# A change to a kernel

A Trainium2 kernel in Tile. Each change is traced through the code before it is run; then its result is given, and at the end why.

## The inputs

From the reference program:

~~~python
kernel_name = 'mk_adj_preln_d1_adj_256_f98fdc'
def setup_inputs(seed: int = 0):
    np.random.seed(seed)
    _w = jnp.asarray
    def _rec_inputs():
        import jax
        import jax.numpy as jnp
        _gk = jax.random.key(seed)
        x = -0.0005207 + 1.001 * jax.random.normal(jax.random.fold_in(_gk, 1), (3327, 256), jnp.float32)
        _a = jax.random.bernoulli(jax.random.fold_in(_gk, 2), 0.00120228, (3327, 3327))
        _a = jnp.logical_or(_a, jnp.eye(3327, dtype=bool))
        _af = _a.astype(jnp.float32)
        _af = _af * jax.random.uniform(jax.random.fold_in(_gk, 3), (3327, 3327), jnp.float32, 0.05, 1)
        adj = _af
        return x, adj
    x, adj = _rec_inputs()
    def _L0_gnn_setup():
        import jax, jax.numpy as jnp
        import numpy as np
        D_IN = 256
        D_ATTN = 64
        STEPS = 2
        TOP_P = 0.9
        TAU = 1.0
        LN_EPS = 1e-05
        N_NODES = 8192
        def _top_p_attention(X, W1, W2, W3):
            q = X @ W1.T @ W2.T
            k = X @ W3.T
            logits = q @ k.T / TAU
            probs = jax.nn.softmax(logits, axis=-1)
            idx = jnp.argsort(-probs, axis=-1)
            sp = jnp.take_along_axis(probs, idx, axis=-1)
            cs = jnp.cumsum(sp, axis=-1)
            keep_sorted = cs - sp < TOP_P
            rows = jnp.arange(probs.shape[0])[:, None]
            mask = jnp.zeros(probs.shape, dtype=bool).at[rows, idx].set(keep_sorted)
            A = probs * mask
            return A / jnp.maximum(A.sum(-1, keepdims=True), 1e-12)
        key = jax.random.key(seed)
        ks = jax.random.split(key, 8)
        N, d, da, steps = (N_NODES, D_IN, D_ATTN, STEPS)
        X = jax.random.normal(ks[0], (N, d), dtype=jnp.float32)
        S = jax.random.uniform(ks[1], (N, N), dtype=jnp.float32)
        W1 = jax.random.normal(ks[2], (da, d), dtype=jnp.float32) / np.sqrt(d)
        W2 = jax.random.normal(ks[3], (da, da), dtype=jnp.float32) / np.sqrt(da)
        W3 = jax.random.normal(ks[4], (da, d), dtype=jnp.float32) / np.sqrt(d)
        U1 = jax.random.normal(ks[5], (steps, d, d), dtype=jnp.float32) / np.sqrt(d)
        U2 = jax.random.normal(ks[6], (steps, d, d), dtype=jnp.float32) / np.sqrt(d)
        ln_g = jnp.ones((d,), dtype=jnp.float32)
        ln_b = jnp.zeros((d,), dtype=jnp.float32)
        return {'X': X, 'S': S, 'W1': W1, 'W2': W2, 'W3': W3, 'U1': U1, 'U2': U2, 'ln_g': ln_g, 'ln_b': ln_b}
    _L0_gnn_all = _L0_gnn_setup()
    _L0_gnn_in = {k: v for k, v in _L0_gnn_all.items() if k in ('W1', 'W2', 'W3', 'U1', 'U2', 'ln_g', 'ln_b', )}
    del _L0_gnn_all
    return {
        "x": x,
        "adj": adj,
        "L0_gnn_W1": _L0_gnn_in["W1"],
        "L0_gnn_W2": _L0_gnn_in["W2"],
        "L0_gnn_W3": _L0_gnn_in["W3"],
        "L0_gnn_U1": _L0_gnn_in["U1"],
        "L0_gnn_U2": _L0_gnn_in["U2"],
        "L0_gnn_ln_g": _L0_gnn_in["ln_g"],
        "L0_gnn_ln_b": _L0_gnn_in["ln_b"],
    }
~~~

## The kernel

This version passes the check below. Parts that the changes do not touch are left out, as marked.

~~~python
import math
from contextlib import ExitStack
import concourse.bass as bass
import concourse.tile as tile
from concourse import mybir
from concourse.masks import make_identity
from concourse._compat import with_exitstack
F32 = mybir.dt.float32
I32 = mybir.dt.int32
I16 = mybir.dt.int16
U8 = mybir.dt.uint8
AF = mybir.ActivationFunctionType
ALU = mybir.AluOpType
AX = mybir.AxisListType
PSUM = bass.MemoryType.PSUM
P = 128
N = 3327
D = 256
DA = 64
NT = (N + P - 1) // P
# ... lines 21 to 42 left out
):
    nc = tc.nc
    const = ctx.enter_context(tc.tile_pool(name="const", bufs=1))
    nodes = ctx.enter_context(tc.tile_pool(name="nodes", bufs=1))
    epool = ctx.enter_context(tc.tile_pool(name="e", bufs=4))
    scan = ctx.enter_context(tc.tile_pool(name="scan", bufs=1))
    adjp = ctx.enter_context(tc.tile_pool(name="adjp", bufs=2))
    tpool = ctx.enter_context(tc.tile_pool(name="tpool", bufs=2))
    row = ctx.enter_context(tc.tile_pool(name="row", bufs=2))
    small = ctx.enter_context(tc.tile_pool(name="small", bufs=4))
    ps_l = ctx.enter_context(tc.tile_pool(name="ps_l", bufs=2, space=PSUM))
    ps_t = ctx.enter_context(tc.tile_pool(name="ps_t", bufs=2, space=PSUM))
    ps_a = ctx.enter_context(tc.tile_pool(name="ps_a", bufs=1, space=PSUM))
    ps_r = ctx.enter_context(tc.tile_pool(name="ps_r", bufs=1, space=PSUM))
    ps_m = ctx.enter_context(tc.tile_pool(name="ps_m", bufs=2, space=PSUM))
# ... lines 58 to 97 left out
    def transposed(rows):
# ... lines 99 to 101 left out
        xT = row.tile([P, ND, P], F32, tag="xT", name="xT", bufs=4)
        nc.scalar.copy(xT, pt[:, :ND, :])
        return xT
    def weights(xa, t, z):
        xT = transposed(xa[:, t, :D])
# ... lines 107 to 109 left out
        q1 = row.tile([DA, P], F32, tag="q1", name="q1")
        nc.scalar.copy(q1, pq[:DA, :P])
        pq2 = ps_m.tile([P, D], F32, tag="pm", name="pq2")
        nc.tensor.matmul(pq2[:DA, :P], w2, q1, start=True, stop=True)
        qT = row.tile([DA, P], F32, tag="qT", name="qT")
        nc.scalar.copy(qT, pq2[:DA, :P])
        e = epool.tile([P, NP], F32, tag="e", name="e")
        for j in range(0, NP, 512):
# ... lines 118 to 120 left out
            nc.scalar.copy(e[:, j : j + w], pl[:, :w])
# ... lines 122 to 173 left out
    def attend(e, xa, dst):
        pa = ps_a.tile([P, D + 1], F32, tag="pa", name="pa")
        for j0 in range(0, NT, 4):
# ... lines 177 to 181 left out
            nc.scalar.copy(eT[:, :w, :], pt[:, :w, :])
            for j in range(w):
                nc.tensor.matmul(pa, eT[:, j, :], xa[:, j0 + j, :],
                                 start=j0 + j == 0, stop=j0 + j == NT - 1)
        ra = small.tile([P, 1], F32, tag="ra", name="ra")
        nc.vector.reciprocal(ra, pa[:, D : D + 1])
        nc.scalar.mul(dst, pa[:, :D], ra)
    def diffuse(xf, t, w, dst):
        pr = ps_r.tile([P, D + 1], F32, tag="pr", name="pr")
        half = NT // 2
        for h in range(2):
            at = adjp.tile([P, half, P], F32, tag="at", name="at")
            nc.sync.dma_start(at, adj[t, :, h * half : (h + 1) * half, :])
            for j in range(half):
                jj = h * half + j
                nc.tensor.matmul(pr[:, :w], at[:, j, :], xf[:, jj, :w],
                                 start=jj == 0, stop=jj == NT - 1)
        if w > D:
            rs = small.tile([P, 1], F32, tag="rs", name="rs")
            nc.vector.tensor_scalar(rs, pr[:, D : D + 1], 1.0, None, ALU.add)
            nc.vector.reciprocal(rrs[:, t : t + 1], rs)
        nc.vector.tensor_tensor(dst, pr[:, :D], xf[:, t, :D], ALU.add)
        nc.gpsimd.tensor_scalar(dst, dst, rrs[:, t : t + 1], None, ALU.mult)
# ... lines 205 to 208 left out
    def finish(t, xf2, xa2):
# ... lines 210 to 215 left out
        pz = ps_m.tile([P, D], F32, tag="pm", name="pz")
        for i, (xT, u, n) in enumerate(parts):
            for c in range(ND):
                nc.tensor.matmul(pz, xT[:, c, :], u[:, n, c, :],
                                 start=i == 0 and c == 0, stop=i == 3 and c == ND - 1)
        y = row.tile([P, D], F32, tag="y", name="y")
        nc.vector.tensor_tensor(y, pz, x0[:, t, :D], ALU.add)
        xr = row.tile([P, D], F32, tag="xr", name="xr")
# ... lines 224 to 232 left out
    for step in range(2):
        xa = (x0, xa1)[step]
        xf = (x0, xf1)[step]
        for t in range(NT):
            xT = transposed(xa[:, t, :D])
# ... lines 238 to 241 left out
            nc.scalar.copy(kT[:, t * P : (t + 1) * P], pk[:DA, :P])
        def start(g):
            z = small.tile([P, 2], F32, tag="z", name="z")
            return z, [weights(xa, t, z[:, i : i + 1]) for i, t in enumerate(groups[g])]
        ready = start(0)
        for g, ts in enumerate(groups):
# ... lines 248 to 251 left out
            for t in ts:
                if step == 0:
                    diffuse(xf, t, D + 1, xf1[:, t, :])
                else:
                    xf2s.append(row.tile([P, D], F32, tag="xf2", name="xf2"))
                    diffuse(xf, t, D, xf2s[-1])
            nucleus(es, z)
            for i, t in enumerate(ts):
                if step == 0:
                    attend(es[i], xa, xa1[:, t, :D])
                else:
                    xa2 = row.tile([P, D], F32, tag="xa2", name="xa2")
                    attend(es[i], xa, xa2)
                    finish(t, xf2s[i], xa2)
import itertools
# ... lines 267 to 273 left out
TOPK = 8 * max(ROUNDS)
# ... lines 275 to 291 left out
def guess_graph_layer(ctx, tc, x, adj, w1t, w2t, w3t, u1t, u2t, ln_g, ln_b, out, flag):
    nc = tc.nc
    const = ctx.enter_context(tc.tile_pool(name="const", bufs=1))
    nodes = ctx.enter_context(tc.tile_pool(name="nodes", bufs=1))
    scan = ctx.enter_context(tc.tile_pool(name="scan", bufs=1))
    adjp = ctx.enter_context(tc.tile_pool(name="adjp", bufs=3))
    tpool = ctx.enter_context(tc.tile_pool(name="tpool", bufs=3))
    row = ctx.enter_context(tc.tile_pool(name="row", bufs=1))
    dram = ctx.enter_context(tc.tile_pool(name="dram", bufs=1, space=bass.MemoryType.DRAM))
    small = ctx.enter_context(tc.tile_pool(name="small", bufs=4))
    ps_l = ctx.enter_context(tc.tile_pool(name="ps_l", bufs=2, space=PSUM))
    ps_t = ctx.enter_context(tc.tile_pool(name="ps_t", bufs=2, space=PSUM))
    ps_a = ctx.enter_context(tc.tile_pool(name="ps_a", bufs=1, space=PSUM))
    ps_r = ctx.enter_context(tc.tile_pool(name="ps_r", bufs=1, space=PSUM))
    V, G, S, PE = nc.vector, nc.gpsimd, nc.scalar, nc.tensor
    rows_of = lambda t: min(P, N - t * P)
    valid = lambda t: 0 <= t < NT
    S.preload_act_table_set("natural_log_exp_and_others")
    x0 = nodes.tile([P, NT, D], F32, tag="x0", name="x0")
    xw = nodes.tile([P, NT, D], F32, tag="xw", name="xw")
    both = nodes.tile([P, 2, HALF, P], F32, tag="both", name="both")
    after = nodes.tile([P, HALF, P], F32, tag="after", name="after")
# ... lines 314 to 357 left out
    gsum = const.tile([DA, DA + 1], F32, tag="gsum", name="gsum")
    G.memset(gsum, 0.0)
# ... lines 360 to 381 left out
    bb = const.tile([P, TOPK + 1], F32, tag="bb", name="bb")
    G.memset(bb[:, 0:1], 0.0)
# ... lines 384 to 395 left out
    def transposed(rows, pt=None, xT=None):
# ... lines 397 to 402 left out
        S.copy(xT, pt[:, :ND, :])
        return xT
    def prep(xT, t):
        j, h = divmod(t, 2)
        pk = ps_t.tile([P, 4, P], F32, tag="pt", name="pk")
        for c in range(ND):
            PE.matmul(pk[:, 0, :], wk[:, c, h * DA : h * DA + P], xT[:, c, :], start=c == 0, stop=c == ND - 1)
        if t in COUNTED:
            for c in range(ND):
                PE.matmul(pk[:, 1, :DA], xT[:, c, :], wk[:, c, :DA], start=c == 0, stop=c == ND - 1)
        kp = (low, high)[h]
        kr = krs[:, t // 2 % 2, :]
        if t in COUNTED:
            S.copy(kr[:, :DA], pk[:, 1, :DA])
        S.copy(after[kp, j, :], pk[kp, 0, :])
        S.copy(query_of(t), pk[query_at(t), 0, :])
        if t not in COUNTED:
            return
        yield
        pg = ps_t.tile([P, 4, P], F32, tag="pt", name="pg")
        PE.matmul(pg[:DA, 0, : DA + 1], kr[:, :DA], kr, start=True, stop=True)
        gt = small.tile([DA, DA + 1], F32, tag="gt", name="gt", bufs=2)
        S.copy(gt, pg[:DA, 0, : DA + 1])
        G.tensor_tensor(gsum, gsum, gt, ALU.add)
    def moments(step, gram):
        gs = small.tile([DA, DA + 1], F32, tag="gs", name="gs", bufs=1)
        n = sum(rows_of(t) for t in COUNTED)
        V.tensor_scalar(gs, gram, 1.0 / n, None, ALU.mult)
        pq = ps_t.tile([P, 4, P], F32, tag="pt", name="pq")
        PE.matmul(pq[:, 0, : DA + 1], w2x[:DA, :], gs, start=True, stop=True)
        V.tensor_copy(qm[:, step, :DA], w2d[:, :DA])
        V.tensor_copy(qm[:, step, DA : DA + 1], pq[:, 0, DA : DA + 1])
        V.tensor_copy(qm[:, step, DA + 1 : 2 * DA + 1], pq[:, 0, :DA])
        V.tensor_scalar(qm[:, step, 2 * DA + 1 :], pq[:, 0, DA : DA + 1], -1.0, None, ALU.mult)
    def project(step, t, queries=True, law=True):
        qp = query_at(t)
        pq = ps_t.tile([P, 4, P], F32, tag="pt", name="pq")
        pm = pq[:, 1:3, :].rearrange("p a b -> p (a b)")[:, : 2 * DA + 2]
        qT = ms = None
        if queries:
            PE.matmul(pq[:, 0, :], w2d[qp, :], query_of(t), start=True, stop=True)
        if law:
            PE.matmul(pm, query_of(t), qm[qp, step, :], start=True, stop=True)
        if queries:
            qT = tpool.tile([P, P], F32, tag="qT", name="qT", bufs=3)
            S.copy(qT, pq[:, 0, :])
        if not law:
            return qT, ms
        mq = small.tile([P, 2 * DA + 2], F32, tag="mq", name="mq", bufs=2)
        S.copy(mq, pm)
        yield
        ms = small.tile([P, 9], F32, tag="ms", name="ms")
        col = lambda k: ms[:, k : k + 1]
        V.scalar_tensor_tensor(mq[:, : DA + 1], mq[:, : DA + 1], 1.0, mq[:, DA + 1 :], ALU.mult, ALU.mult,
                               accum_out=col(1))
        minus = mq[:, 2 * DA + 1 :]
        G.tensor_tensor(col(2), col(1), half[:, 1:2], ALU.pow)
        G.tensor_scalar(ms[:, 3:7], of_s, col(2), 1.0e-4, ALU.mult, ALU.add)
        G.tensor_scalar(col(7), col(1), 0.5, minus, ALU.mult, ALU.subtract)
        G.tensor_scalar(col(7), col(7), 0.25, LNY - 0.25 * math.log(0.1 / N), ALU.mult, ALU.add)
        G.tensor_scalar(col(8), col(1), minus, col(4), ALU.subtract, ALU.add)
        return qT, col
    def laws(ts):
        at = lambda k, a, b: law[:, k, a:b]
        few_of = [ts[h::2][n : n + 3] for n in range(0, len(ts), 3) for h in range(2)]
        for few in filter(len, few_of):
            pq = ps_t.tile([P, 4, P], F32, tag="pt", name="pq")
            pm = pq.rearrange("p a b -> p (a b)")[:, : 3 * (2 * DA + 2)].rearrange("p (t n) -> p t n", t=3)
            for k, t in enumerate(few):
                PE.matmul(pm[:, k, :], query_of(t), qm[query_at(t), 1, :], start=True, stop=True)
            wide = scan.tile([P, NP], F32, tag="w", name="wide")
            mq = wide[:, : 3 * (2 * DA + 2)].rearrange("p (t n) -> p t n", t=3)
            V.tensor_copy(mq[:, : len(few)], pm[:, : len(few)])
            V.tensor_copy(law[:, 2, few[0] : few[-1] + 1 : 2], mq[:, : len(few), DA])
            for k, t in enumerate(few):
                V.scalar_tensor_tensor(mq[:, k, : DA + 1], mq[:, k, : DA + 1], 1.0, mq[:, k, DA + 1 :],
                                       ALU.mult, ALU.mult, accum_out=at(1, t, t + 1))
            yield
        a, b = ts[0], ts[-1] + 1
        s, var, m = (at(k, a, b) for k in range(3))
        S.activation(s, var, AF.Ln, bias=con(7))
        S.activation(s, s, AF.Exp, scale=0.5)
        for k, c in ((3, SQG[0]), (4, SQG[2]), (5, -SQK[0]), (6, -SQK[2])):
            G.tensor_scalar(at(k, a, b), s, c, 1.0e-4, ALU.mult, ALU.add)
        G.tensor_tensor(at(4, a, b), at(4, a, b), var, ALU.add)
        G.tensor_tensor(at(4, a, b), at(4, a, b), m, ALU.add)
        G.tensor_scalar(m, m, 0.25, LNY - 0.25 * math.log(0.1 / N), ALU.mult, ALU.add)
        G.tensor_scalar(var, var, 0.125, None, ALU.mult)
        G.tensor_tensor(var, var, m, ALU.add)
    def law_of(t):
        return lambda k: law[:, {7: 1, 8: 4}.get(k, k), t : t + 1]
    def weights(step, t, live, known=True):
        r = dict(Z=rec[:, step, 3, t : t + 1])
        qT, r["ms"] = yield from project(step, t, law=known and not step)
        if known and step:
            r["ms"] = law_of(t)
        yield
        r["ms"] = r["ms"] or early.get(t)
        r["e"] = e = es[(2, 3, 0, 1, 4, 5)[t % 6] if step else t % 4]
        r["za"] = za = small.tile([P, CUT + 1], F32, tag="za", name="za")
        live[step, t] = r
        w = HALF * P
        wd = w // CUT
        for n in range(CUT):
# ... lines 507 to 513 left out
            if n < CUT - 1:
                S.activation(e.rearrange("p (a n) -> p a n", a=2)[:, :, c : c + wd], pl[:, :, :wd],
                             AF.Exp, accum_out=za[:, n : n + 1])
                yield
# ... lines 518 to 521 left out
    def guessed(r, g):
        r["col"] = col = lambda k: g[:, k : k + 1]
        ms = r["ms"]
        S.activation(r["za"], r["za"], AF.Copy, accum_out=r["Z"])
        S.activation(col(0), r["Z"], AF.Ln)
        S.activation(col(2), col(0), AF.Relu, scale=-0.25, bias=ms(7))
        S.activation(col(2), col(2), AF.Exp, scale=-1.0, bias=con(6))
        S.activation(col(3), col(2), AF.Square, bias=con(3))
        S.activation(col(9), col(3), AF.Exp, scale=ms(3), bias=ms(8))
# ... lines 531 to 535 left out
        S.activation(ja, e, f, bias=guess, scale=sign, accum_out=total)
    def measured_once(r):
        e, ms = r["e"], r["ms"]
        col = guessed(r, small.tile([P, 17], F32, tag="g", name="g"))
        S.activation(col(4), col(2), AF.Square, bias=con(4))
        S.activation(col(11), col(4), AF.Identity, scale=ms(5), bias=ms(6))
        S.activation(col(1), col(0), AF.Exp, scale=-1.0, bias=con(5))
# ... lines 543 to 546 left out
        yield
        oa = small.tile([P, 3], F32, tag="oa", name="oa")
        through(e, AF.Relu, col(9), -1.0, oa[:, 0:1])
        yield
        through(e, AF.Sign, col(9), -1.0, oa[:, 1:2])
        yield
        S.activation(col(3), oa[:, 0:1], AF.Identity, scale=-1.0, bias=col(8))
        S.activation(col(4), oa[:, 1:2], AF.Relu, scale=col(7), bias=col(3))
        S.activation(col(6), col(4), AF.Ln, scale=col(1), bias=con(2))
        S.activation(col(3), col(4), AF.Square, scale=col(1), bias=con(1))
        S.activation(col(3), col(3), AF.Ln, scale=0.5, bias=col(10))
        S.activation(col(3), col(3), AF.Identity, scale=-1.0, bias=col(6))
        S.activation(col(3), col(3), AF.Exp, scale=col(11))
        yield
# ... lines 561 to 565 left out
    def measured_twice(r):
        e, ms = r["e"], r["ms"]
        col = guessed(r, small.tile([P, 18], F32, tag="g", name="g"))
        S.activation(col(1), col(0), AF.Exp, scale=-1.0, bias=con(5))
        S.activation(col(11), col(2), AF.Square, bias=con(4))
        G.tensor_scalar(col(11), col(11), ms(5), ms(6), ALU.mult, ALU.add)
        G.tensor_scalar(col(5), col(1), OFFSET[1], None, ALU.mult)
        yield
        oa = small.tile([P, 3], F32, tag="oa", name="oa")
        through(e, AF.Relu, col(9), -1.0, oa[:, 0:1])
        yield
        through(e, AF.Sign, col(9), -1.0, oa[:, 1:2])
        yield
        V.tensor_scalar(col(3), oa[:, 1:2], float(NP), col(9), ALU.add, ALU.mult)
        V.tensor_scalar(col(4), col(3), 0.5, oa[:, 0:1], ALU.mult, ALU.subtract)
        S.activation(col(6), col(4), AF.Ln, scale=col(1), bias=con(2))
        S.activation(col(6), col(6), AF.Exp, scale=col(11))
        S.activation(col(13), col(6), AF.Copy, scale=col(9))
# ... lines 584 to 586 left out
        yield
        through(e, AF.Sign, col(13), -1.0, oa[:, 2:3])
        yield
# ... lines 590 to 594 left out
        S.activation(col(2), d1, AF.Abs, scale=col(1), bias=con(1))
        S.activation(col(2), col(2), AF.Ln, scale=0.2, bias=col(10))
        S.activation(col(3), d1, AF.Ln, scale=col(1), bias=con(2))
        S.activation(col(2), col(2), AF.Identity, scale=-1.0, bias=col(3))
# ... lines 599 to 602 left out
        yield
        S.activation(col(3), col(2), AF.Exp, scale=col(11))
        yield
# ... lines 606 to 609 left out
    def settle(step, t, r):
        e, col, Z = r["e"], r["col"], r["Z"]
        n = 8 * ROUNDS[step]
        d2 = small.tile([P, 1], F32, tag="d2", name="d2")
        need = small.tile([P, 1], F32, tag="need", name="need")
        w = scan.tile([P, NP], F32, tag="w", name="w")
        V.scalar_tensor_tensor(w, e, col(16), e, ALU.is_lt, ALU.mult, accum_out=d2)
        V.tensor_scalar(need, Z, -0.1, d2, ALU.mult, ALU.add)
        yield
        cand = small.tile([P, NSEG * 8], F32, tag="cand", name="cand", bufs=1)
        for s in range(NSEG):
            V.max(cand[:, 8 * s : 8 * s + 8], w[:, s * SEG : min(NP, (s + 1) * SEG)])
            if s in (NSEG // 2 - 1, NSEG - 1):
                yield
        at = lambda k: rec[:, step, k, t : t + 1]
        V.tensor_reduce(at(0), cand.rearrange("p (s k) -> p s k", k=8)[:, :, 7], AX.X, ALU.max)
        for k in range(ROUNDS[step]):
            b8 = bb[:, 1 + 8 * k : 9 + 8 * k]
            V.max(b8, cand)
            if k < ROUNDS[step] - 1:
                V.match_replace(cand, b8, cand, 0.0)
            if k == 2:
                yield
        b = bb[:, 1 : n + 1]
        cum = small.tile([P, TOPK], F32, tag="cum", name="cum", bufs=1)
        V.tensor_tensor_scan(cum[:, :n], bb[:, :n], bb[:, :n], 0.0, ALU.add, ALU.max)
        dr = small.tile([P, TOPK], F32, tag="dr", name="dr", bufs=1)
        V.tensor_scalar(dr[:, :n], cum[:, :n], need, None, ALU.is_ge)
        V.scalar_tensor_tensor(cum[:, :n], dr[:, :n], BIG, b, ALU.mult, ALU.add)
        V.tensor_reduce(at(1), cum[:, :n], AX.X, ALU.min)
        yield
        r["ra"] = ra = small.tile([P, 1], F32, tag="ra", name="ra")
        if t in (0, NT - 1):
            rb = small.tile([P, 1], F32, tag="rb", name="rb", bufs=1)
            for a, b_, r_ in ((0, FIRST, ra), (FIRST, NP, rb)):
                V.scalar_tensor_tensor(e[:, a:b_], e[:, a:b_], at(1), e[:, a:b_], ALU.is_ge, ALU.mult, accum_out=r_)
            V.tensor_tensor(ra, ra, rb, ALU.add)
        else:
            V.scalar_tensor_tensor(e, e, at(1), e, ALU.is_ge, ALU.mult, accum_out=ra)
        V.reciprocal(ra, ra)
        yield
        V.tensor_tensor(cum[:, :n], dr[:, :n], b, ALU.mult)
        V.tensor_reduce(at(2), cum[:, :n], AX.X, ALU.max)
    def prove(step):
        v8, t, tn, Z = (rec[:, step, k, :] for k in range(4))
        ok = small.tile([P, NT], F32, tag="cum", name="ok", bufs=1)
        o2 = small.tile([P, NT], F32, tag="dr", name="o2", bufs=1)
        V.tensor_tensor(ok, v8, t, ALU.is_lt)
        V.tensor_tensor(o2, tn, t, ALU.is_lt)
        V.tensor_tensor(ok, ok, o2, ALU.mult)
        for a, c, op in ((tn, 0.0, ALU.is_gt), (t, 0.5 * BIG, ALU.is_lt),
                         (Z, 1.0e-30, ALU.is_gt), (Z, BIG, ALU.is_lt)):
            V.scalar_tensor_tensor(ok, a, c, ok, op, ALU.mult)
        V.tensor_scalar(ok, ok, 0.5, None, ALU.is_lt)
        n = N - (NT - 1) * P
        f = small.tile([P, 1], F32, tag="f", name="f")
        V.tensor_reduce(f, ok[:, : NT - 1], AX.X, ALU.add)
        V.tensor_tensor(fl, fl, f, ALU.add)
        V.tensor_tensor(fl[:n], fl[:n], ok[:n, NT - 1 :], ALU.add)
        if step == 0:
            V.tensor_scalar(ok, lists[:, :, LIST - 1], 0.0, None, ALU.is_gt)
            V.tensor_tensor(o2, lists[:, :, LIST], over, ALU.add)
            V.scalar_tensor_tensor(ok, o2, float(P), ok, ALU.is_gt, ALU.add)
            V.tensor_reduce(f, ok, AX.X, ALU.add)
            V.tensor_tensor(fl, fl, f, ALU.add)
    class Sums:
        def __init__(self, step, live, xa, ahead):
            self.step, self.live, self.xa, self.ahead = step, live, xa, ahead
            self.turned, self.eT, self.out = 0, {}, {}
        def turn(self, g, made):
            while self.turned <= min(g + self.ahead, PARTS * (made + 1) - 1):
                t, k = divmod(self.turned, PARTS)
                e, j0 = self.live[self.step, t]["e"], 4 * k
                w = min(4, NT - j0)
                pt = ps_t.tile([P, 4, P], F32, tag="pt", name="pt")
                for j in range(w):
                    PE.transpose(pt[:, j, :], e[:, (j0 + j) * P : (j0 + j + 1) * P], ident)
                eT = tpool.tile([P, 4, P], F32, tag="eT", name="eT", bufs=3)
                S.copy(eT[:, :w, :], pt[:, :w, :])
                self.eT[self.turned] = eT
                self.turned += 1
        def sum(self, g):
# ... lines 692 to 697 stand in the diff
                PE.matmul(self.pa, eT[:, c - 4 * k, :], self.xa[:, j, :], start=c == 0, stop=c == NT - 1)
            if k < PARTS - 1:
# ... lines 700 to 709 stand in the diff
        for t in range(NT):
            fm = small.tile([P, NT], F32, tag="fm", name="fm", bufs=2)
            size = HALF if t < HALVES else AD
            for j0 in range(0, NT, size):
                n = min(size, NT - j0)
                at = (roomy[(2 * t + j0 // HALF) % 4] if t < HALVES else
                      adjp.tile([P, AD, P], F32, tag="at", name="at", bufs=2))
                nc.sync.dma_start(at[:, :n], adj[t, :, j0 : j0 + n, :])
                V.tensor_reduce(fm[:, j0 : j0 + n], at[:, :n], AX.X, ALU.max, apply_absolute_value=True)
                if j0 + n < NT:
                    yield
            V.scalar_tensor_tensor(fm, fm, 0.0, back, ALU.is_gt, ALU.mult)
            V.memset(fm[:, t : t + 1], 0.0)
            ls = lists[:, t, :]
            V.max(ls[:, :8], fm)
            V.match_replace(fm, ls[:, :8], fm, 0.0)
            V.max(ls[:, 8:LIST], fm)
            G.tensor_scalar(index[:, t, :DIRECT], ls[:, :DIRECT], -1.0, float(NONE), ALU.mult, ALU.add)
            of = small.tile([P, LIST], F32, tag="of", name="of", bufs=2)
            V.tensor_scalar(of[:, DIRECT:], ls[:, DIRECT:LIST], 0.0, None, ALU.is_gt, ALU.add,
                            accum_out=over[:, t : t + 1])
            done.append(t)
            yield
    def packed(t):
        assert t in done
        ls, ov = lists[:, t, :], over[:, t : t + 1]
        pb = ps_t.tile([P, 4, P], F32, tag="pt", name="pb")
        PE.matmul(pb[:, 0, :1], upto, ov, start=True, stop=True)
        S.copy(ls[:, LIST:], pb[:, 0, :1])
        yield
        ohs[t] = oh = small.tile([P, P], F32, tag="oh", name="oh", bufs=2)
        V.tensor_scalar(oh, place, ov, ls[:, LIST:], ALU.subtract, ALU.is_lt)
        V.scalar_tensor_tensor(oh, place, ls[:, LIST:], oh, ALU.is_ge, ALU.mult)
    def gathered(t):
        oh = ohs.pop(t)
        ls, n = lists[:, t, :], LIST - DIRECT
        po = ps_t.tile([P, 4, P], F32, tag="pt", name="po")
        PE.matmul(po[:, 0, : n + 1], oh, ls[:, DIRECT:], start=True, stop=True)
        lo = small.tile([P, n], F32, tag="lo", name="lo", bufs=2)
        S.copy(lo, po[:, 0, :n])
        nth = small.tile([P, 1], F32, tag="nth", name="nth")
        S.activation(nth, po[:, 0, n : n + 1], AF.Identity, scale=-1.0, bias=part)
        yield
        of = small.tile([P, LIST], F32, tag="of", name="of", bufs=2)
        V.scalar_tensor_tensor(of[:, :n], place[:, :n], nth, lo, ALU.is_equal, ALU.mult, accum_out=nth)
        G.tensor_scalar(index[:, t, DIRECT:], nth, -1.0, float(NONE), ALU.mult, ALU.add)
        ac = adjp.tile([P, KT, P], F32, tag="ac", name="ac", bufs=2)
        nc.sync.dma_start(ac[:, KT - 1, :], adj[t, :, t, :])
        acs[t] = ac
        G.tensor_tensor(ac[:, KT - 1, :], ac[:, KT - 1, :], ident, ALU.add)
        rows = adj.rearrange("t p j r -> (t p j) r")
        for k in range(KT - 1):
            G.indirect_dma_start(out=ac[:, k, :], out_offset=None, in_=rows,
                                 in_offset=bass.IndirectOffsetOnAxis(ap=index[:, t, k : k + 1], axis=0),
                                 element_offset=t * P * NT * P)
        run(fetched(bx, t, D + 1))
    def fetched(table, t, w):
        xgs[t] = xg = adjp.tile([P, KT - 1, D + 1], F32, tag="xg", name="xg", bufs=2)
        rows = table.rearrange("p j d -> (p j) d")
        for k in range(KT - 1):
            G.indirect_dma_start(out=xg[:, k, :w], out_offset=None, in_=rows,
                                 in_offset=bass.IndirectOffsetOnAxis(ap=index[:, t, k : k + 1], axis=0))
            yield
    def diffuse(ac, xg, own, w):
        pr = ps_r.tile([P, 2 * D], F32, tag="pr", name="pr")
        for k in range(KT):
            PE.matmul(pr[:, :w], ac[:, k, :], own if k == KT - 1 else xg[:, k, :w],
                      start=k == 0, stop=k == KT - 1)
            if k < KT - 1:
                yield
        return pr
# ... lines 781 to 796 stand in the diff
        mv = spread_of(y)
        yield
        xr = row.tile([P, D], F32, tag="xr", name="xr", bufs=1)
        nc.sync.dma_start(xr, x[t * P : (t + 1) * P])
        rstd = inverse(mv)
        nm = small.tile([P, 1], F32, tag="nm", name="nm")
        G.tensor_scalar(nm, mv[:, 0:1], rstd, -1.0, ALU.mult, ALU.mult)
        yield
        if t == NT - 1:
            G.tensor_tensor(xr, xr, bet, ALU.add)
            V.scalar_tensor_tensor(y, y, mv[:, 0:1], gam, ALU.subtract, ALU.mult)
            V.scalar_tensor_tensor(y, y, rstd, xr, ALU.mult, ALU.add)
        else:
            S.activation(y, y, AF.Identity, bias=nm, scale=rstd)
            G.tensor_tensor(y, y, gam, ALU.mult)
            G.tensor_tensor(xr, xr, bet, ALU.add)
            G.tensor_tensor(y, y, xr, ALU.add)
        h = min(P, N - t * P)
        nc.sync.dma_start(out[t * P : t * P + h], y[:h])
    def proof():
        prove(1)
        yield
        pf = ps_t.tile([P, 4, P], F32, tag="pt", name="pf")
        PE.matmul(pf[:1, 0, :1], fl, ones, start=True, stop=True)
        V.tensor_copy(flag, pf[:1, 0, :1])
    live, ohs, acs, xgs, done, early = {}, {}, {}, {}, [], {}
    none = iter(())
    def run(work, n=99):
        for _ in range(n):
            next(work, None)
    def returned(work):
        while True:
            try:
                next(work)
            except StopIteration as end:
                return end.value[1]
    hT = xw.rearrange("p t (c r) -> p t c r", r=P)
    def products():
        for t in range(NT):
            pool, tag = ((ps_r, "pr"), (ps_a, "pa"))[t % 2]
            pz = pool.tile([P, 2 * D], F32, tag=tag, name="pz")
            for c in range(ND):
                PE.matmul(pz, hT[:, t, c, :], u1[:, c].rearrange("p n d -> p (n d)"),
                          start=c == 0, stop=c == ND - 1)
            u = uh[:, t % 4, :]
            (V.tensor_copy if t < MADE and t % 2 or t >= MADE and t % 3 == 0 else S.copy)(u[:, : 2 * D], pz)
            nc.sync.dma_start(ax[t], u[:, :D])
            nc.sync.dma_start(bx[:, t, :], u[:, D:])
            yield
    wide = scan.tile([P, NP], F32, tag="w", name="wide")
    roomy = [e[:, k * HALF * P : (k + 1) * HALF * P].rearrange("p (j r) -> p j r", r=P)
             for e in (wide, es[2]) for k in range(2)]
    lister, product = listed(), products()
    begun = [weights(0, t, live, False) for t in range(3)]
    pgram = ps_a.tile([P, 2 * D], F32, tag="pa", name="pgram")
    scaled, turned, made = {}, {}, {}
    for q in range(HALF + 5):
        if 0 <= q - 3 < HALF:
            k, pk = q - 3, made.pop(q - 3)
            V.tensor_copy(both[:, :, k, :], pk[:, :2, :])
            if 2 * k in COUNTED:
                V.tensor_copy(krs[:, k % 2, :DA], pk[:, 2, :DA])
        if q < HALF:
            mv = small.tile([P, 2, 2], F32, tag="mv2", name="mv2", bufs=2)
            rn = small.tile([P, 2, 2], F32, tag="rn2", name="rn2", bufs=3)
            for h in range(2):
                st = small.tile([P, 6], F32, tag="bn", name="st")
                V.bn_stats(st, x0[:, 2 * q + h, :])
                V.bn_aggr(mv[:, h, :], st)
            G.tensor_scalar(rn[:, 0, :], mv[:, :, 1], LN_EPS, None, ALU.add)
            G.tensor_tensor(rn[:, 0, :], rn[:, 0, :], half[:, 0::3], ALU.pow)
            G.tensor_tensor(rn[:, 1, :], mv[:, :, 0], rn[:, 0, :], ALU.mult)
            G.tensor_scalar(rn[:, 1, :], rn[:, 1, :], -1.0, None, ALU.mult)
            scaled[q] = rn
        if q >= 5:
            run(lister, 1)
        if 0 <= q - 2 < HALF:
            k, pt = q - 2, turned.pop(q - 2)
            S.copy(hT[:, 2 * k : 2 * k + 2].rearrange("p t c r -> p (t c) r"), pt)
            pk = ps_t.tile([P, 4, P], F32, tag="pt", name="pk")
            for h in range(2):
                for c in range(ND):
                    PE.matmul(pk[:, h, :], wk[:, c, h * DA : h * DA + P], hT[:, 2 * k + h, c, :],
                              start=c == 0, stop=c == ND - 1)
            if 2 * k in COUNTED:
                for c in range(ND):
                    PE.matmul(pk[:, 2, :DA], hT[:, 2 * k, c, :], wk[:, c, :DA], start=c == 0, stop=c == ND - 1)
            made[k] = pk
        if 0 <= q - 1 < HALF:
            k, rn = q - 1, scaled.pop(q - 1)
            pt = ps_t.tile([P, 4, P], F32, tag="pt", name="pt")
            for h in range(2):
                t = 2 * k + h
                S.activation(x0[:, t, :], x0[:, t, :], AF.Relu, bias=rn[:, 1, h : h + 1], scale=rn[:, 0, h : h + 1])
                for c in range(ND):
                    PE.transpose(pt[:, 2 * h + c, :], x0[:, t, c * P : (c + 1) * P], ident)
            turned[k] = pt
        if 0 <= q - 4 < HALF and 2 * (q - 4) in COUNTED:
            k = q - 4
            kr = krs[:, k % 2, :]
            PE.matmul(pgram[:DA, : DA + 1], kr[:, :DA], kr, start=2 * k == COUNTED[0], stop=2 * k == COUNTED[-1])
        if q == 6:
            run(begun[0], 1)
        if q in (8, 11, 14):
            run(begun[0], 1)
        if q in (9, 12):
            run(begun[q // 3 - 2], 1)
        if q == 5:
            for n in range(2):
                nc.sync.dma_start(u1[:, :, n], u1t[n].rearrange("(c p) e -> p c e", p=P))
        if q == 10:
            pw = ps_t.tile([P, 4, P], F32, tag="pt", name="pw")
            PE.transpose(pw[:, 0, :], w2d, ident)
            S.copy(w2x, pw[:, 0, :])
    moments(0, pgram[:DA, : DA + 1])
    for k in range(3):
        early[k] = returned(project(0, k, queries=False))
    live[0, 0]["ms"] = early[0]
    run(begun[0])
    run(packed(0))
    for n in range(2):
# ... lines 918 to 923 stand in the diff
        nc.sync.dma_start(*((own[:, :D], vx[:, t, :]) if step else (own, bx[:, t, :])))
        s1 = row.tile([P, D], F32, tag="s1", name="s1", bufs=4)
        nc.sync.dma_start(s1, (sx if step else ax)[t])
        a, w = acs.pop(t), D + 1 - step
        pr = yield from diffuse(a, xgs.pop(t), own[:, :w], w)
        if step == 0:
            nc.sync.dma_start(cx[t], a.rearrange("p k r -> p (k r)"))
        yield
        if step == 0:
            V.reciprocal(rr, pr[:, D : D + 1])
        V.scalar_tensor_tensor(s1, pr[:, :D], rr, s1, ALU.mult, ALU.add)
        if step == 0:
            nc.sync.dma_start(vx[:, t, :], s1)
        else:
            live["f", t] = s1
    def refetch(t):
        acs[t] = adjp.tile([P, KT, P], F32, tag="ac", name="ac", bufs=2)
        nc.sync.dma_start(acs[t].rearrange("p k r -> p (k r)"), cx[t])
        yield from fetched(vx, t, D)
    PLAN = (("mdsssa", "mcdsssa", "edawwp", "msda", "mpdea", "gdwwq", "emgq"),
# ... lines 944 to 950 stand in the diff
    fetching = itertools.chain(*(refetch(t) for t in range(NT)))
    LATE = (1, 4)
    BLOCKS = ({}, {1: (0, 1), 2: ()})
    trace, begin = nc.cur_bb.bb.instructions, len(nc.cur_bb.bb.instructions)
    work = dict(m=none, d=none, f=none)
    later = {}
    ordered = []
    for step in range(2):
        sums = Sums(step, live, xw if step else x0, AHEAD[step])
        for i in range(-1, NT + 2):
            if step == 0 and i == NT - 3:
                begun = [weights(1, t, live, False) for t in range(3)]
            if step == 1 and i == -1:
                ordered.append(len(trace))
            if step == 1 and i == -1:
                run(begun[0])
                prove(0)
                for e in es[4:]:
                    G.memset(e[:, N:NP], 0.0)
            work.update(
                n=work["m"],
# ... lines 972 to 995 stand in the diff
                work["b"] = itertools.islice(product, MADE if i else NT)
            for k in range(PARTS):
                g = PARTS * (i - 1) + k - LATE[step]
# ... lines 999 to 1005 stand in the diff
                for n in BLOCKS[step].get(k, (0,)) if summing else ():
                    ended = sums.sum(g + n)
                    if ended and step == 0:
                        live["r", ended[0]] = ended[1]
                    elif ended:
                        work["f"] = finish(ended[0], live.pop(("f", ended[0])), *ended[1])
            if step == 1 and i == -1:
                run(work["m"])
            if step == 0 and i == -1:
                G.memset(es[2][:, N:NP], 0.0)
            if step and i < 1:
# ... lines 1017 to 1026 stand in the diff
        for one_, next_ in zip(queue, queue[1:]):
            tc.add_manual_dep(next_, one_.name, IN_ORDER, reason="order of the text")
@with_exitstack
def tile_graph_layer(ctx, tc, *args):
    keep = ctx.enter_context(tc.tile_pool(name="keep", bufs=1))
    flag = keep.tile([1, 1], I32, tag="flag", name="flag")
    guess_graph_layer(tc, *args, flag)
    failed = tc.nc.values_load(flag[0:1, 0:1], min_val=0, max_val=1 << 20)
    with tc.If(failed > 0):
        search_graph_layer(tc, *args)
def kernel(x, adj, L0_gnn_W1, L0_gnn_W2, L0_gnn_W3, L0_gnn_U1, L0_gnn_U2, L0_gnn_ln_g, L0_gnn_ln_b):
    import numpy as np
    import concourse.bacc as bacc
    from concourse.bass_utils import run_bass_kernel_spmd
    xp = np.zeros((NP, D), np.float32)
    xp[:N] = np.asarray(x)
    ap = np.zeros((NP, NP), np.float32)
    ap[:N, :N] = np.asarray(adj)
    given = {
        "x": xp,
        "adj": ap.reshape(NT, P, NT, P).transpose(0, 3, 2, 1),
        "w1t": np.asarray(L0_gnn_W1).T,
        "w2t": np.asarray(L0_gnn_W2).T,
        "w3t": np.asarray(L0_gnn_W3).T,
        "u1t": np.asarray(L0_gnn_U1).transpose(0, 2, 1),
        "u2t": np.asarray(L0_gnn_U2).transpose(0, 2, 1),
        "ln_g": np.asarray(L0_gnn_ln_g).reshape(1, D),
        "ln_b": np.asarray(L0_gnn_ln_b).reshape(1, D),
    }
    nc = bacc.Bacc("TRN2", target_bir_lowering=False, num_devices=1)
    arrays, args = {}, []
    for name, a in given.items():
        a = np.ascontiguousarray(a)
        arrays[f"in_{name}"] = a
        args.append(nc.dram_tensor(f"in_{name}", a.shape, mybir.dt.from_np(a.dtype), kind="ExternalInput").ap())
    args.append(nc.dram_tensor("out_0", (N, D), F32, kind="ExternalOutput").ap())
    with tile.TileContext(nc) as tc:
        tile_graph_layer(tc, *args)
    r = run_bass_kernel_spmd(nc, [arrays], core_ids=[0])
    return r.results[0]["out_0"]
~~~

## The check

Each version is built for the chip and then run in the instruction-level simulator with its race detector on. The run must end, and the outputs must be finite and agree with the reference within bounds. A version can fail by a data race, a semaphore race, a deadlock, NaN or inf, wrong values, a read of memory that it has not written, or a refusal by the build. The simulator fills memory that was never written with NaN and refuses most reads of bytes that still belong to an earlier tile. Tile gives a tile its slot at its first write; tiles of one tag take their slots in the order in which the code first writes them, while other ready work may be reordered; a deadlock over slots is found when the kernel is built.

## Change 1, to the kernel above

~~~diff
--- before.py
+++ after.py
@@ -692,6 +692,10 @@
             t, k = divmod(g, PARTS)
             if k == 0:
                 self.pa = ps_a.tile([P, 2 * D], F32, tag="pa", name="pa")[:, :D]
+                if not self.step:
+                    self.dst = row.tile([P, D], F32, tag="xa", name="xa", bufs=2)
+                    if rows_of(t) < P:
+                        V.memset(self.dst, 0.0)
             eT = self.eT.pop(g)
             for c in range(4 * k, min(4 * k + 4, NT)):
                 j = c % HALF * 2 + c // HALF
@@ -700,10 +704,7 @@
                 return None
             if self.step:
                 return t, (self.pa, self.live.pop((self.step, t))["ra"])
-            n = rows_of(t)
-            dst = row.tile([P, D], F32, tag="xa", name="xa", bufs=2)
-            if n < P:
-                V.memset(dst, 0.0)
+            n, dst = rows_of(t), self.dst
             S.activation(dst[:n], self.pa[:n], AF.Copy, scale=self.live.pop((self.step, t))["ra"][:n])
             return t, dst
     def listed():
@@ -781,16 +782,22 @@
     def first_end(t):
         aT = transposed(live.pop(("r", t)))
         yield
-        pz = ps_r.tile([P, 2 * D], F32, tag="pr", name="pz")
+        if t == NT - 1:
+            yield from prep(aT, t)
+            yield
+        pool, tag = (ps_a, "pa") if t == NT - 1 else (ps_r, "pr")
+        pz = pool.tile([P, 2 * D], F32, tag=tag, name="pz")
         for c in range(ND):
             PE.matmul(pz, aT[:, c, :], u2[:, c].rearrange("p n d -> p (n d)"), start=c == 0, stop=c == ND - 1)
-        S.copy(xw[:, t, :], pz[:, D:])
+        copy = V.tensor_copy if t == NT - 1 else S.copy
+        copy(xw[:, t, :], pz[:, D:])
         sv = row.tile([P, D], F32, tag="sv", name="sv", bufs=2)
-        S.copy(sv, pz[:, :D])
+        copy(sv, pz[:, :D])
         G.tensor_tensor(sv, sv, x0[:, t, :], ALU.add)
         nc.sync.dma_start(sx[t], sv)
-        yield
-        yield from prep(aT, t)
+        if t < NT - 1:
+            yield
+            yield from prep(aT, t)
     def finish(t, y, pa, ra):
         V.scalar_tensor_tensor(y, pa, ra, y, ALU.mult, ALU.add)
         yield
@@ -918,6 +925,13 @@
         nc.sync.dma_start(u2[:, :, n], u2t[n].rearrange("(c p) e -> p c e", p=P))
     nc.sync.dma_start(gam, ln_g.to_broadcast([P, D]))
     nc.sync.dma_start(bet, ln_b.to_broadcast([P, D]))
+    def foreseen():
+        moments(1, gsum)
+        for t in range(3):
+            yield
+            early[t] = returned(project(1, t, queries=False))
+            if (1, t) in live:
+                live[1, t]["ms"] = early[t]
     def spread(step, t):
         rr = rrs[:, t : t + 1]
         own = row.tile([P, D + 1], F32, tag="own", name="own", bufs=2)
@@ -944,7 +958,10 @@
             ("llcmss", "lnms", "lwwnfd", "lcmdsssggggg", "fsmwqdf", "llmdf", "lmwd"))
     LAST = {NT - 1: ("cfss", "cn", "nd", "sss", "fdddddsf", "f", ""), NT: ("c", "", "", "ff", "ff", "fv", "f"),
             NT + 1: ("fv", "f", "", "", "f", "f", "f")}
-    OPEN = {-1: ("llcmss", "lnms", "lwwnfd", "lcmdsssggggg", "fmgswqdf", "llmdf", "lmwfdm"),
+    END = {NT - 1: ("mdsss", "mcdsss", "edwwp", "msd", "mpde", "gdwwq", "emgql"),
+           NT: ("l", "cl", "el", "", "e", "", "e"),
+           NT + 1: ("", "ee", "ssw", "ess", "sssss", "ssss", "")}
+    OPEN = {-1: ("llcmss", "lnms", "lnfd", "lcmdsssggggg", "fmgsqdf", "llmwdf", "lmwfdm"),
             0: ("cmssggg", "nms", "wwnfd", "cmdsss", "fsmgwqdf", "mdf", "mwd"),
             1: ("cmss", "nms", "wwnfd", "cmdsssggggg", "fsmwqdf", "mgdf", "mwd")}
     OPEN[2] = OPEN[3] = OPEN[1]
@@ -972,24 +989,30 @@
                 c=work["d"],
                 d=settle(step, i, live[step, i]) if valid(i) else none,
                 m=measured(step, live[step, i + 1]) if valid(i + 1) else none,
-                s=spread(step, i - 2 + 2 * step) if valid(i - 2 + 2 * step) else none,
+                s=(itertools.chain(spread(0, NT - 2), spread(0, NT - 1)) if step == 0 and i == NT + 1 else
+                   spread(step, i - 2 + 2 * step) if valid(i - 2 + 2 * step) and (step or i < NT) else none),
                 w=later.pop((step, i + 2), none),
                 e=first_end(i - 2) if step == 0 and valid(i - 2) else none,
                 a=itertools.islice(lister, 9 if i else 3) if step == 0 else none,
                 p=packed(i + 1) if step == 0 and i >= 0 and valid(i + 1) else none,
                 g=fetching if step else gathered(i) if valid(i) else none,
                 b=none, q=none, v=proof() if step and i == NT else work.get("v", none),
-                l=laws(range(3, NT)) if step and i == -1 else work["l"] if step and i == 0 else none,
+                l=laws(range(3, NT)) if step and i == -1 else work["l"] if step and i == 0 else
+                  foreseen() if step == 0 and i == NT - 1 else work.get("l", none) if not step else none,
             )
             if i >= 0 and valid(i + 3):
                 later[step, i + 3] = weights(step, i + 3, live)
                 work["q"] = itertools.islice(later[step, i + 3], 2 - step)
-            if step == 0 and i >= NT - 2 and i < NT + 1:
+            if step == 0 and i == NT + 1:
+                work["w"] = begun[0]
+            if step == 1 and i == 0:
+                work["w"] = begun[2]
+            if step == 0 and i >= NT - 2 and i < NT:
                 work["w"] = itertools.islice(begun[i - NT + 2], CUT - 1)
             if step == 0 and i >= NT - 3 and i < NT:
                 work["q"] = itertools.islice(begun[i - NT + 3], 1)
             if i == -1:
-                work["w"] = begun[1] if step == 0 else itertools.chain(begun[1], begun[2])
+                work["w"] = begun[1]
             if step == 0 and i == 0:
                 work["w"] = begun[2]
             if step == 0 and i < 1:
@@ -999,7 +1022,7 @@
                 summing = valid(g // PARTS)
                 if step and valid((g + AHEAD[1]) // PARTS):
                     sums.turn(g + (k == 2), min(i, NT - 1))
-                for c in "bb" + ({**OPEN, **LAST}.get(i, PLAN[1]) if step else PLAN[0])[k]:
+                for c in "bb" + ({**OPEN, **LAST}.get(i, PLAN[1]) if step else END.get(i, PLAN[0]))[k]:
                     next(work[c], None)
                 if summing and not step:
                     sums.turn(g, min(i, NT - 1))
@@ -1017,10 +1040,6 @@
                 next(fetching)
             for c in ("lcnwqsepb" if i > -1 else "cnwqsepb") if step else "cmwqsepgb":
                 run(work[c])
-            if step == 0 and i == NT:
-                moments(1, gsum)
-                for t in range(3):
-                    live[1, t]["ms"] = returned(project(1, t, queries=False))
     run(work["f"])
     for engine, since in ((PE.engine, begin), (S.engine, begin), (V.engine, begin), (G.engine, ordered[0])):
         queue = [i for i in trace[since:] if i.engine == engine]
~~~

### Trace

1. Hunks in order.
 - `Sums.sum`: the step-0 tile `xa` (row, 2 slots) is created, and zeroed for t = 25, at part 0 instead of at the last part.
 - `first_end`: for t = 25, `prep` runs before the product, whose PSUM tile moves from `pr` to `pa`, and its two copies move from ScalarE to VectorE.
 - `foreseen`: the former end-of-i=NT code (`moments(1, gsum)` plus three projections) becomes a generator writing `early` and `live`.
 - `END`: new step-0 schedules for i = 25, 26, 27. `OPEN[-1]` has two `w`s instead of four, at k = 5 and k = 6.
 - `work.update`: both last spreads are chained at i = 27, and `l` carries `foreseen`. `begun[0]` finishes at i = 27 and `begun[2]` at step 1, i = 0.
 - The block at i == NT is removed.

2. `xa`: NT = 26, and `eT` parts of four give PARTS = 7 (k runs to 6). With `g = PARTS * (i - 1) + k - LATE[step]` and LATE 1, tile 24 ends at g = 174 (i = 26, k = 0) and tile 25 starts at g = 175 (i = 26, k = 1). First writes are activation(24), then memset(25), still in tile order. Slot 25 reuses that of tile 23, which `transposed(live.pop(("r", t)))` reads at i = 25. For full tiles the activation covers all 128 rows; for 25 the memset covers the rows past n. No unwritten byte remains.

3. Does first_end(25) find `("r", 25)`? Tile 25 ends at g = 181, which is i = 27, k = 0, after that trip's letters, and END there has "" at k = 0. The first `e` is at k = 1, so the key exists. For tile 24 it is set at i = 26, k = 0, and `e` comes first at k = 2.

4. `begun[0]` now runs its last chunk at i = 27, k = 2 ("ssw"). That chunk needs the last columns of both halves of `after`, key tiles 24 and 25. first_end(24) is run out at i = 26 (`e` in "cmwqsepgb"). For 25, "ee" at k = 1 does the transposition, then `prep`, whose `S.copy(after[kp, j, :], ...)` stands before any yield. So both keys are written ahead of `w` in the text, and Tile orders the read after them. This is the reason for `prep` first.

5. Can `pr` (one slot) be caught open? A spread holds `pr` across its yields. At i = 27 two spreads are chained while first_end(25) takes its third `e` at k = 3, in the middle of spread 24. With the product in `pr`, a new tile would be first written before the old one's last reader, a text-order deadlock. The diff has `pool, tag = (ps_a, "pa")` for this tile, so `pr` is not requested. At i = 26 no spread runs (`step or i < NT` is false), so first_end(24) has `pr` alone. At i = 25 the `s` count (3+3+1) and `e` places match PLAN[0]; only `a` is dropped and `l` added. `chain` opens spread 25 only after 24 has read its `pr`.

6. Is `pa` free then? Its previous tile is the sum of 25, read by `S.activation(dst[:n], self.pa[:n], ...)` at k = 0. The step-1 sums come later. The tile is 2·256·4 = 2048 bytes, one bank, with a single accumulation group open. VectorE reads one PSUM operand and writes SBUF, which is legal. Bank collisions between engines are ordered by Tile's tracking.

7. Delaying spread 24 keeps `ac`, `xg` (2 slots each) alive longer. gathered(24) and gathered(25) fill the two slots at i = 24 and 25. The next allocators are `refetch` and `fetched(vx, ...)`, reached only in step 1, since `g` is none for step 0 past i = 25. The trailing `run(work[c])` allows 99 advances for both spreads. END's 13 `s` equal two spreads less one shared advance if KT = 6, which agrees with seven per trip in PLAN[0]. KT itself is left out. All of `vx` is written before step 1 gathers from it.

8. `foreseen`: `l` advances come at i = 25, k = 6 (moments), then i = 26, k = 0, 1, 2 (early 0, 1, 2). All four are consumed before `work["l"]` becomes `laws`. Is `gsum` complete at i = 25? first_end(23) belongs to that trip, 24 to the next. The old place followed 24. If 24 were in COUNTED, one of its terms would be missing. COUNTED's definition is left out; printed lines only exclude odd tiles. The effect would be a poorer threshold estimate, `n` still counting 24; `prove` checks candidates and `flag` leads to the search path. No wrong output follows from printed lines.

9. Stale `early`: `begun[0]` and `begun[1]` pick up step-0 entries in `r["ms"] or early.get(t)` at i = 24 and 25. `foreseen` replaces both through `live[1, t]["ms"] = early[t]`, as both are in `live` by then. `begun[2]` has only made its first advance (the `q` at i = 25), so `(1, 2)` is absent, the guard skips it, and at step 1 it reads the fresh `early[2]`. The first reader, measured(1, 0), comes at step 1, i = -1. The `ms` tag has 4 slots: three new ones at i = 26, with step-0 measurements run out by i = 24.

10. Delayed `begun[2]`: its `qT` (3 slots) is held until step 1, i = 0. `qT(3)` at i = 0 takes `begun[0]`'s slot, finished at i = 27; `qT(4)` at i = 1 takes `begun[1]`'s, finished at i = -1; `qT(5)` at i = 2 takes `begun[2]`'s, run out at the end of i = 0. `za` order remains 0, 1, 2, 3, because weights(1, 3) makes only its first advance at i = 0. measured(1, live[1, 2]) is built at i = 1, after `live` is set. Buffer `es[0]` held step-0 tile 24, transposed by i = 26.

11. PSUM `pt` (2 slots): moments, projections and `prep` each read their tile in the same advance that writes it. gathered and packed do likewise. Interleaving opens no cycle with the per-engine text-order edges.

12. settle(25) at i = 25 still gets six `d`, reaching the mask of `e`, and its `c` at i = 26, k = 1 is kept, so the transpositions of 25 read masked values as before.

13. Weighing: no failing access was found. The riskiest new one is `begun[0]` reading key tile 25 at i = 27, closed by "ee" at k = 1 with `prep` ahead of the product; next is the product beside an open `pr`, closed by the `pa` choice. The remaining doubt is COUNTED, and left-out lines. The forecast is a pass.

Verdict before the run: it passes the check (chance of passing: 86 in 100).

### Result

The version passed the check.

## Why change 1 passed

A near version deadlocked:

~~~text
DeadlockException: Deadlock detected!
Tile xr_9466 (needed by I-9467, InstDMACopy from kernel.py::806) is waiting for a slot of tag 'xr' (without tag= or offset=, a tile's tag is its name) of pool 'row' (bufs=1); all of that tag's slots are held by xr_9230.
Tile ac_8623 (needed by I-8624, InstDMACopy from kernel.py::954) is waiting for a slot of tag 'ac' (without tag= or offset=, a tile's tag is its name) of pool 'adjp' (bufs=2); all of that tag's slots are held by ac_8080, ac_8304.
[cut]
~~~

From that version to this one:

~~~diff
--- before.py
+++ after.py
@@ -786,5 +786,6 @@
             yield from prep(aT, t)
             yield
-        pz = ps_r.tile([P, 2 * D], F32, tag="pr", name="pz")
+        pool, tag = (ps_a, "pa") if t == NT - 1 else (ps_r, "pr")
+        pz = pool.tile([P, 2 * D], F32, tag=tag, name="pz")
         for c in range(ND):
             PE.matmul(pz, aT[:, c, :], u2[:, c].rearrange("p n d -> p (n d)"), start=c == 0, stop=c == ND - 1)
~~~

The weak spot is step 0, i = 27. `itertools.chain(spread(0, NT - 2), spread(0, NT - 1))` runs there beside first_end(25). `END` gives "ee" at k = 1, "ssw" at k = 2 and "ess" at k = 3, so the product of first_end(25) is written after two advances of spread 24. Its `pr` tile is then only partly accumulated, because `diffuse` yields between matmuls.

Pool `ps_r` has `bufs=1`. With the product also tagged `pr`, its first matmul waits for a slot that is freed only after spread 24's remaining matmuls and the VectorE reads that follow. Those matmuls stand later in the text, and the loop `tc.add_manual_dep(next_, one_.name, IN_ORDER, ...)` fixes PE order. That is a cycle.

`pool, tag = (ps_a, "pa") if t == NT - 1 else (ps_r, "pr")` breaks it: `pa` was last read at k = 0 of that trip.

The near version lacks only this choice, and it deadlocked at the build. Its printed message names `ac`, both slots held, and `xr`, not `pr`. Likely the held `ac` tiles are those of tiles 24 and 25, kept by the stuck spreads; the part naming `pr` may be cut.

The deciding rule, that a slot is freed only after its last reader, comes from the code's order and Tile's allocation.

On a chip. No chip run of this version is shown, and a pass in the simulator leaves that open.

The trace in hindsight. The forecast was right. Step 5 decided it: it predicted the "text-order deadlock" for a product left in `pr`, which agrees with the near version's deadlock, and step 6 showed `pa` free. Recounted: tile 25 ends at g = 181, i = 27, k = 0; `END` has 2+2+5+4 = 13 `s` at i = 27; trip 25 has 7 `s` and 6 `d`, as in `PLAN[0]`. Steps 7, 8 and 12 rest partly on left-out constants (KT, COUNTED, ROUNDS). The pass settles that the outputs agree on these inputs, but not whether tile 24 belongs to COUNTED, since the search path could cover a poor guess.

To carry over. When generators are re-interleaved under fixed per-engine text order, check for every one-slot PSUM tag that no new tile is first written between the yields of a generator still accumulating into the old one.
